# A change to a kernel

A Trainium2 kernel in Tile for eight cores. Each change is traced through the code before it is run; then its result is given, and at the end why.

## The inputs

From the reference program:

~~~python
kernel_name = 'mk_vit_tower_d1_tok_img512_r4_c966cf'
~~~

The reference program's inputs, by name, type and shape, before any split over the cores:

~~~text
x: bfloat16 [64, 3, 224, 224]
L0_tok_W: bfloat16 [128, 2352]
L0_tok_b: bfloat16 [128]
L0_tok_class_token: bfloat16 [1, 128]
L0_tok_pos_embed: bfloat16 [65, 128]
L0_attn_Wq: bfloat16 [128, 128]
L0_attn_bq: bfloat16 [128]
L0_attn_Wk: bfloat16 [128, 128]
L0_attn_bk: bfloat16 [128]
L0_attn_Wv: bfloat16 [128, 128]
L0_attn_bv: bfloat16 [128]
L0_attn_Wo: bfloat16 [128, 128]
L0_attn_bo: bfloat16 [128]
L0_ffn_ln_scale: bfloat16 [128]
L0_ffn_ln_bias: bfloat16 [128]
L0_ffn_shared_in_w: bfloat16 [512, 128]
L0_ffn_shared_out_w: bfloat16 [128, 256]
L0_ffn_shared_out_b: bfloat16 [128]
L0_ffn_expert_in_w: bfloat16 [512, 128]
L0_ffn_expert_out_weight: bfloat16 [8, 128, 256]
L0_ffn_expert_out_bias: bfloat16 [8, 128]
L0_ffn_group_gate_w: bfloat16 [2, 128]
L0_ffn_expert_gate_w: bfloat16 [8, 128]
L0_ffn_group_bias: bfloat16 [2]
L0_ffn_expert_bias: bfloat16 [8]
~~~

## The kernel

This version passes the check below.

~~~python
from concourse import mybir
import concourse.bass as bass
BF = mybir.dt.bfloat16
F32 = mybir.dt.float32
F32R = mybir.dt.float32r
ALU = mybir.AluOpType
ACT = mybir.ActivationFunctionType
AX = mybir.AxisListType
LN_EPS = 1e-5
NI = 4
NW = 2
SEQ = 65
L = NI * SEQ
NP = NI * 64
H = NI // 2
def input_shard_spec():
    return {"x": (("core_a", "core_b", "hbm"), None, None, None)}
def kernel(tc, ins, outs):
    nc = tc.nc
    x = ins["x"]
    out = outs[0]
    V, S, G, T = nc.vector, nc.scalar, nc.gpsimd, nc.tensor
    with tc.sbuf_pool(name="const", bufs=1) as cp, \
            tc.sbuf_pool(name="work", bufs=2) as wp, \
            tc.psum_pool(name="pwa", bufs=4) as pwa, \
            tc.psum_pool(name="pwk", bufs=1) as pwk, \
            tc.psum_pool(name="pwb", bufs=3) as pwb:
        def sml(shape, dt, name, w=0):
            return (pwa, pwb)[w].tile(shape, dt, name=name, tag="m")
        W = cp.tile([128, 128 * 56], BF, name="W")
        nc.sync.dma_start(out=W[:, :2352], in_=ins["L0_tok_W"][:, :])
        xt = [[cp.tile([128, H, 3584], BF, name=f"xt{w}{hf}") for hf in range(2)] for w in range(NW)]
        lsem = [tc.alloc_semaphore(f"load{k}") for k in range(4)]
        for w in range(NW):
            for hf in range(2):
                sem = lsem[2 * w + hf]
                with tc.tile_critical(name=f"loadx{w}{hf}", done={(sem, 16 * 3 * H): [xt[w][hf]]}):
                    for j in range(H):
                        for c in range(3):
                            nc.sync.dma_start(
                                out=xt[w][hf][64 * hf + 14 * c:64 * hf + 14 * (c + 1), j, :].rearrange("p (a b) -> p a b", a=8),
                                in_=x[w * NI + hf * H + j, c].rearrange("(a p e) w -> p a (e w)", a=8, e=2)).then_inc(sem, 16)
        ones = cp.tile([128, 128], BF, name="ones")
        V.memset(ones[:], 1.0)
        wz = cp.tile([128, 512], BF, name="wz")
        V.memset(wz[:].bitcast(F32), 0.0)
        vec = cp.tile([32, 128], BF, name="vec")
        V.memset(vec[:], 0.0)
        V.memset(W[:, 2352:3584].bitcast(F32), 0.0)
        V.memset(W[:, 3584 + 2352:].bitcast(F32), 0.0)
        ident = cp.tile([128, 128], BF, name="ident")
        G.memset(ident[:], 0.0)
        G.affine_select(out=ident[:], in_=ident[:], compare_op=ALU.not_equal, fill=1.0, base=0,
                        pattern=[[-1, 128]], channel_multiplier=1)
        wu = sml([128, 512], F32, "wu", 1)
        for k in range(9):
            T.matmul(wu[:], lhsT=ones[:], rhs=wz[:], start=True, stop=True)
        S.preload_act_table_set("natural_log_exp_and_others")
        onem = cp.tile([128, 128], BF, name="onem")
        V.memset(onem[:], 1.0 / 128)
        onem32 = cp.tile([128, 128], F32R, name="onem32")
        V.tensor_copy(onem32[:], onem[:])
        cmat = cp.tile([128, 128], BF, name="cmat")
        V.tensor_sub(cmat[:], ident[:], onem[:])
        cmat32 = cp.tile([128, 128], F32, name="cmat32")
        G.tensor_copy(cmat32[:], cmat[:])
        sel = cp.tile([128, 8], BF, name="sel")
        V.tensor_reduce(sel[:], ident[:].rearrange("p (r j) -> p j r", r=4)[:, 0:8, :], axis=AX.X, op=ALU.max)
        b16 = cp.tile([128, 8, 16], BF, name="b16")
        G.affine_select(out=b16[:], in_=ones[:].rearrange("p (a b) -> p a b", a=8), compare_op=ALU.is_ge, fill=0.0,
                        base=0, pattern=[[-16, 8], [0, 16]], channel_multiplier=1)
        G.affine_select(out=b16[:], in_=b16[:], compare_op=ALU.is_ge, fill=0.0,
                        base=15, pattern=[[16, 8], [0, 16]], channel_multiplier=-1)
        parm = cp.tile([128, 2], F32, name="parm")
        for p in range(2):
            V.reduce_sum(parm[:, p:p + 1], b16[:, p::2, 0], axis=AX.X)
        id64 = cp.tile([128, 64], BF, name="id64")
        V.tensor_add(id64[:], ident[:, 0:64], ident[:, 64:128])
        halfo = cp.tile([128, 2, 65], BF, name="halfo")
        V.memset(halfo[:], 0.0)
        V.memset(halfo[0:64, 0, :], 1.0)
        V.memset(halfo[64:128, 1, :], 1.0)
        oexp = cp.tile([65, 2, 2, 16], BF, name="oexp")
        V.memset(oexp[:], 0.0)
        for p in range(2):
            V.memset(oexp[:, p, p, :], 1.0)
        thr = cp.tile([128, 4, 4], F32, name="thr")
        V.memset(thr[:], -1e-37)
        G.affine_select(out=thr[:], in_=thr[:], compare_op=ALU.is_gt,
                        fill=0.0, base=0, pattern=[[1, 4], [-1, 4]], channel_multiplier=0)
        epsc = cp.tile([128, 3], F32, name="epsc")
        V.memset(epsc[:, 0:1], LN_EPS)
        V.memset(epsc[:, 1:2], LN_EPS * LN_EPS / (1.0 + LN_EPS))
        V.memset(epsc[:, 2:3], 1e-6)
        ones32 = cp.tile([1, 128], F32, name="ones32")
        V.memset(ones32[:], 1.0)
        pe = cp.tile([65, 128], BF, name="pe")
        wqkvo = cp.tile([128, 4, 128], BF, name="wqkvo")
        grow = cp.tile([1, 10], BF, name="grow")
        vec2 = cp.tile([32, 128], BF, name="vec2")
        V.memset(vec2[:], 0.0)
        G.dma_start(out=pe[:], in_=ins["L0_tok_pos_embed"][:, :])
        G.dma_start(out=vec[0:1, :], in_=ins["L0_tok_b"][:].unsqueeze(0))
        G.dma_start(out=vec[1:2, :], in_=ins["L0_tok_class_token"][:, :])
        for r, n in enumerate(["L0_attn_bq", "L0_attn_bk", "L0_attn_bv", "L0_attn_bo"]):
            G.dma_start(out=vec[2 + r:3 + r, :], in_=ins[n][:].unsqueeze(0))
        for r, n in enumerate(["L0_attn_Wq", "L0_attn_Wk", "L0_attn_Wv", "L0_attn_Wo"]):
            G.dma_start(out=wqkvo[:, r, :], in_=ins[n][:, :])
        for r, n in enumerate(["L0_ffn_ln_scale", "L0_ffn_ln_bias"]):
            G.dma_start(out=vec2[r:r + 1, :], in_=ins[n][:].unsqueeze(0))
        G.dma_start(out=vec2[2:4, :], in_=ins["L0_ffn_group_gate_w"][:, :])
        G.dma_start(out=vec2[4:12, :], in_=ins["L0_ffn_expert_gate_w"][:, :])
        G.dma_start(out=grow[:, 0:2], in_=ins["L0_ffn_group_bias"][:].unsqueeze(0))
        G.dma_start(out=grow[:, 2:10], in_=ins["L0_ffn_expert_bias"][:].unsqueeze(0))
        vex = [cp.tile([65, 2, NI, 4, 2, 16], BF, name=f"vex{w}") for w in range(NW)]
        for w in range(NW):
            V.memset(vex[w][:].rearrange("s p i r a d -> s (p i r a d)").bitcast(F32), 0.0)
        win = cp.tile([128, 2, 4, 128], BF, name="win")
        nc.sync.dma_start(out=win[:, 1], in_=ins["L0_ffn_expert_in_w"].rearrange("(a p) c -> p a c", p=128))
        nc.sync.dma_start(out=win[:, 0], in_=ins["L0_ffn_shared_in_w"].rearrange("(a p) c -> p a c", p=128))
        wex = cp.tile([128, 8, 256], BF, name="wex")
        nc.sync.dma_start(out=wex[:], in_=ins["L0_ffn_expert_out_weight"].rearrange("e c k -> c e k"))
        wso = cp.tile([128, 256], BF, name="wso")
        nc.sync.dma_start(out=wso[:], in_=ins["L0_ffn_shared_out_w"][:, :])
        borow = cp.tile([1, 128], BF, name="borow")
        G.dma_start(out=borow[:], in_=ins["L0_attn_bo"][:].unsqueeze(0))
        e8 = cp.tile([1, 9], BF, name="e8")
        V.memset(e8[:], 0.0)
        V.memset(e8[:, 8:9], 1.0)
        eb = cp.tile([9, 128], BF, name="eb")
        G.dma_start(out=eb[0:8, :], in_=ins["L0_ffn_expert_out_bias"][:, :])
        G.dma_start(out=eb[8:9, :], in_=ins["L0_ffn_shared_out_b"][:].unsqueeze(0))
        hT = [cp.tile([128, NI, SEQ], F32, name=f"hT{w}") for w in range(NW)]
        hb = [cp.tile([128, NI, SEQ], BF, name=f"hb{w}") for w in range(NW)]
        lo = [cp.tile([128, NI, SEQ], BF, name=f"lo{w}") for w in range(NW)]
        NC = NI * NW
        fl = [cp.tile([128, NP + (NC if w == NW - 1 else 0)], BF, name=f"fl{w}") for w in range(NW)]
        rsc = cp.tile([128, NC], F32, name="rsc")
        atc = cp.tile([128, NC], BF, name="atc")
        ats = [cp.tile([128, NI, SEQ], BF, name=f"at{w}") for w in range(NW)]
        qcm = cp.tile([128, 8], BF, name="qcm")
        cnt = []
        for w in range(NW):
            c_ = cp.tile([128, 3, 9], BF, name=f"cnt{w}")
            V.memset(c_[:, :, 8:9], 1.0)
            cnt.append(c_)
        mine = [cp.tile([128, 2 + w, 128], BF, name=f"mine{w}") for w in range(NW)]
        G.memset(mine[1][:, 2, :], 0.0)
        every = [cp.tile([128, 8, 2 + w, 128], BF, name=f"every{w}") for w in range(NW)]
        with tc.manual_schedule(engines={mybir.EngineType.PE}):
            V.tensor_copy(W[:, 3584:3584 + 2352], W[:, 0:2352])
            WT = cp.tile([128, 56, 128], BF, name="WT")
            Wv = W[:].rearrange("p (m s) -> p m s", s=56)
            for g in range(7):
                pt = sml([128, 8, 128], BF, "pt", g % 2)
                for u in range(8):
                    T.transpose(pt[:, u, :], Wv[:, :, g * 8 + u], ident[:])
                if g % 2:
                    S.copy(WT[:, g * 8:(g + 1) * 8, :], pt[:])
                else:
                    V.tensor_copy(WT[:, g * 8:(g + 1) * 8, :], pt[:])
            def tokens(w, chunk):
                tps = [sml([128, H, 64], F32, f"tok{hf}", w) for hf in range(2)]
                xv = [xt[w][hf][64 * hf:64 * hf + 42].rearrange("p i (a e x j) -> p i a e x j", a=8, e=2, x=8) for hf in range(2)]
                for s in range(56):
                    for hf in range(2):
                        T.matmul(tps[hf][:].rearrange("p i (a x) -> p i a x", a=8), lhsT=WT[64 * hf:64 * hf + 42, s, :],
                                 rhs=xv[hf][:, :, :, s // 28, :, s % 28], start=s == 0, stop=s == 55)
                    if (s + 1) % chunk == 0 and s != 55:
                        yield
                tokens_out(w, tps)
                yield
            def tokens_out(w, tps):
                for dst in (hb[w], hT[w]):
                    for hf in range(2):
                        V.scalar_tensor_tensor(out=dst[:, hf * H:(hf + 1) * H, 1:65], in0=tps[hf][:], scalar=colf[:, 0:1],
                                               in1=peT[:, 1:65].unsqueeze(1).broadcast_to([128, H, 64]), op0=ALU.add, op1=ALU.mult)
                G.tensor_sub(lo[w][:].rearrange("p i s -> p (i s)"), hT[w][:].rearrange("p i s -> p (i s)"), hb[w][:].rearrange("p i s -> p (i s)"))
            npair = NI // 2
            tokA = tokens(0, 28)
            next(tokA)
            pv = sml([128, 96], BF, "pv", 1)
            T.transpose(pv[:, 0:32], vec[:, :], ident[0:32, 0:32])
            colf = cp.tile([128, 32], F32, name="colf")
            V.tensor_copy(colf[:], pv[:, 0:32])
            pv2 = sml([128, 66], BF, "pv2", 1)
            T.transpose(pv2[:, 0:65], pe[:, :], ident[0:65, 0:65])
            peT = cp.tile([128, 65], BF, name="peT")
            V.tensor_copy(peT[:], pv2[:, 0:65])
            ccol = cp.tile([128, 1], F32, name="ccol")
            V.tensor_mul(ccol[:], colf[:, 1:2], peT[:, 0:1])
            for w in range(NW):
                V.tensor_copy(hb[w][:, :, 0], ccol[:].broadcast_to([128, NI]))
                G.tensor_copy(hT[w][:, :, 0], ccol[:].broadcast_to([128, NI]))
            next(tokA)
            wT = cp.tile([128, 4, 128], BF, name="wT")
            pt = sml([128, 4, 128], BF, "ptq", 1)
            for r in range(4):
                T.transpose(pt[:, r, :], wqkvo[:, r, :], ident[:])
            S.copy(wT[:], pt[:, 0:4, :])
            def prep():
                bvb = cp.tile([128, 2], BF, name="bvb")
                V.tensor_copy(bvb[:, 0:1], colf[:, 4:5])
                pb = sml([128, 16], F32, "pb", 1)
                T.matmul(pb[:, 0:1], lhsT=wT[:, 3, :], rhs=bvb[:, 0:1], start=True, stop=True)
                V.tensor_add(bo2[:], pb[:, 0:1], colf[:, 5:6])
                bv9 = cp.tile([128, 9], BF, name="bv9")
                V.memset(bv9[:], 0.0)
                V.tensor_copy(bv9[:, 8:9], bvb[:, 0:1])
                pe9 = sml([9, 128], F32, "pe9", 1)
                T.matmul(pe9[:], lhsT=bv9[:], rhs=wT[:, 3, :], start=True, stop=False)
                T.matmul(pe9[:], lhsT=e8[:], rhs=borow[:], start=False, stop=True)
                V.tensor_add(eb2[:], pe9[:], eb[:])
                wm = cp.tile([128, 1], F32, name="wm")
                V.reduce_sum(wm[:], wT[:, 3, :], axis=AX.X)
                V.tensor_scalar_mul(wm[:], wm[:], -1.0 / 128)
                wc = cp.tile([128, 128], F32, name="wc")
                V.tensor_scalar_add(wc[:], wT[:, 3, :], wm[:])
                V.tensor_copy(woc[:, 0, :], wc[:])
                V.tensor_sub(woc[:, 1, :], wc[:], woc[:, 0, :])
                yield
                cb = sml([128, 16], F32, "cb", 1)
                T.matmul(cb[:, 0:1], lhsT=cmat32[:], rhs=bo2[:], start=True, stop=True)
                V.tensor_copy(cbo[:], cb[:, 0:1])
                yield
                pw = sml([128, 32], BF, "pw", 1)
                T.transpose(pw[:], vec2[:, :], ident[0:32, 0:32])
                V.tensor_copy(col2[:], pw[:])
                V.tensor_scalar_mul(ls2[:], col2[:, 0:1], (1.0 + LN_EPS) ** -0.5)
                V.tensor_scalar_mul(gT32[:], col2[:, 2:12], ls2[:])
                pg = sml([1, 10], F32, "pg", 1)
                T.matmul(pg[:], lhsT=col2[:, 1:2], rhs=col2[:, 2:12], start=True, stop=True)
                V.tensor_add(grow32[:], pg[:], grow[:])
                gb = sml([128, 10], F32, "gb", 1)
                T.matmul(gb[:], lhsT=ones32[:], rhs=grow32[:], start=True, stop=True)
                V.tensor_copy(growb[:], gb[:])
                yield
            bo2 = cp.tile([128, 1], F32, name="bo2")
            eb2 = cp.tile([9, 128], BF, name="eb2")
            woc = cp.tile([128, 2, 128], BF, name="woc")
            cbo = cp.tile([128, 1], F32, name="cbo")
            col2 = cp.tile([128, 32], F32, name="col2")
            ls2 = cp.tile([128, 1], F32, name="ls2")
            gT32 = cp.tile([128, 10], F32, name="gT32")
            grow32 = cp.tile([1, 10], F32, name="grow32")
            growb = cp.tile([128, 10], F32, name="growb")
            mark = {}
            warm = pwk.tile([1, 512], F32, name="warm")
            def keep_warm(dep, n=1):
                for _ in range(n):
                    T.matmul(warm[:], lhsT=dep, rhs=wz[:], start=True, stop=True)
            def flat(t):
                return t[:].rearrange("p i s -> p (i s)")
            def attention(w):
                hbf = flat(hb[w])
                hc = sml([128, L], F32, "hc", w)
                T.matmul(hc[:], lhsT=cmat[:], rhs=hbf, start=True, stop=True)
                keep_warm(hbf[:, 0:1], w)
                yield
                sq = wp.tile([128, L], BF, name="sq")
                S.square(sq[:], hc[:])
                va = sml([128, L], F32, "va", w)
                T.matmul(va[:], lhsT=onem[:], rhs=sq[:], start=True, stop=True)
                keep_warm(sq[:, 0:1], w)
                yield
                rstd = wp.tile([128, L], F32, name="rstd")
                S.activation(rstd[:], va[:], ACT.Ln, bias=epsc[:, 0:1])
                S.activation(rstd[:], rstd[:], ACT.Exp, scale=-0.5)
                xn = wp.tile([128, NI, SEQ], BF, name="xn")
                xnf = flat(xn)
                V.tensor_mul(xnf, hc[:], rstd[:])
                kp = sml([128, L], F32, "kp", w)
                T.matmul(kp[:], lhsT=wT[:, 1, :], rhs=xnf, start=True, stop=True)
                qp = sml([128, L], F32, "qp", w)
                T.matmul(qp[:], lhsT=wT[:, 0, :], rhs=xnf, start=True, stop=True)
                keep_warm(xnf[:, 0:1], w)
                yield
                kr = wp.tile([128, NI, SEQ], BF, name="kr")
                krf = flat(kr)
                V.tensor_scalar(krf, kp[:], colf[:, 3:4], 0.0, op0=ALU.add, op1=ALU.max)
                qr = wp.tile([128, NI, SEQ], BF, name="qr")
                S.activation(flat(qr), qp[:], ACT.Relu, bias=colf[:, 2:3])
                vp = sml([65, NI, 4, 2, 16], F32, "vp", w)
                for i in range(NI):
                    T.matmul(vp[:, i].rearrange("p r a d -> p (r a d)"), lhsT=xn[:, i, :], rhs=wT[:, 2, :], start=True, stop=True)
                ks = sml([128, L], F32, "ks", w)
                T.matmul(ks[:], lhsT=b16[:].rearrange("p a b -> p (a b)"), rhs=krf, start=True, stop=True)
                keep_warm(krf[:, 0:1], 1)
                rk = wp.tile([128, NI, SEQ], F32, name="rk")
                S.activation(flat(rk), ks[:], ACT.Ln, bias=epsc[:, 2:3])
                S.activation(flat(rk), flat(rk), ACT.Exp, scale=-1.0)
                qx = wp.tile([128, NI, 2, 64], BF, name="qx")
                for p in range(2):
                    V.scalar_tensor_tensor(out=qx[:, :, p, :], in0=qr[:, :, 1:65], scalar=parm[:, p:p + 1], in1=rk[:, :, 1:65],
                                           op0=ALU.mult, op1=ALU.mult)
                if w == 0:
                    qc = wp.tile([128, 1], F32, name="qc")
                    V.tensor_mul(qc[:], qr[:, 0, 0:1], rk[:, 0, 0:1])
                    V.tensor_mul(qcm[:], b16[:, :, 0], qc[:].broadcast_to([128, 8]))
                for p in range(2):
                    S.copy(vex[w][:, p, :, :, p, :], vp[:, :, :, p, :])
                yield
                ngs = []
                for rp in range(2):
                    s1 = [sml([128, npair, 2, SEQ], F32, "s1", w) for _ in range(2)]
                    for pr in range(npair):
                        for a in range(2):
                            for r in range(2):
                                for hf in range(2):
                                    R = 32 * (2 * rp + r)
                                    T.matmul(s1[r][64 * hf:64 * hf + 64, pr, a], lhsT=qx[R:R + 32, 2 * pr + hf, a, :],
                                             rhs=kr[R:R + 32, 2 * pr + hf, :], start=True, stop=True)
                    keep_warm(qx[:, 0, 0, 0:1])
                    for r in range(2):
                        ngm = wp.tile([128, npair, 2], BF, name=f"ngm{2 * rp + r}")
                        V.tensor_reduce(ngm[:], s1[r][:], axis=AX.X, op=ALU.max, negate=True)
                        ngs.append(ngm)
                    yield
                P = wp.tile([65, 4, 2, NI, SEQ], BF, name="P")
                c1 = sml([8, NI, SEQ], F32, "c1", w)
                T.matmul(c1[:].rearrange("h i s -> h (i s)"), lhsT=qcm[:], rhs=krf, start=True, stop=True)
                ngc = wp.tile([8, NI], BF, name="ngc")
                V.tensor_reduce(ngc[:], c1[:], axis=AX.X, op=ALU.max, negate=True)
                for rp in range(2):
                    st = [sml([65, NI, 2, 64], F32, "st", w) for _ in range(2)]
                    for i in range(NI):
                        for r in range(2):
                            R = 32 * (2 * rp + r)
                            T.matmul(st[r][:, i], lhsT=kr[R:R + 32, i, :], rhs=qx[R:R + 32, i],
                                     start=i == 0, stop=False, skip_group_check=True)
                    for r in range(2):
                        for i in range(NI):
                            pr, a = divmod(i, 2)
                            T.matmul(st[r][:, 2 * pr:2 * pr + 2, a, :], lhsT=ngs[2 * rp + r][:, pr, a:a + 1].broadcast_to([128, SEQ]),
                                     rhs=ident[:].rearrange("p (h q) -> p h q", h=2), start=False, stop=i == NI - 1,
                                     skip_group_check=True)
                        S.activation(P[:, 2 * rp + r, :, :, 1:65], st[r][:].rearrange("s i a q -> s a i q"), ACT.Exp)
                    if rp == 0:
                        yield
                keep_warm(ngs[3][:, 0, 0:1])
                sc = sml([65, NI, 8], F32, "sc", w)
                for i in range(NI):
                    T.matmul(sc[:, i, :], lhsT=kr[:, i, :], rhs=qcm[:], start=True, stop=False, skip_group_check=True)
                    T.matmul(sc[:, i, :], lhsT=ngc[:, i:i + 1].broadcast_to([8, SEQ]), rhs=ident[0:8, 0:8], start=False, stop=True,
                             skip_group_check=True)
                S.activation(P[:, :, :, :, 0].rearrange("s r a i -> s (r a) i"), sc[:].rearrange("s i h -> s h i"), ACT.Exp)
                yield
                den = sml([128, NI, SEQ], F32, "den", w)
                av = sml([128, NI, SEQ], F32, "av", w)
                for p in range(2):
                    for r in range(4):
                        T.matmul(den[32 * r:32 * r + 32], lhsT=oexp[:, p].rearrange("s a d -> s (a d)"), rhs=P[:, r, p],
                                 start=p == 0, stop=p == 1, tile_position=(0, 32 * r), skip_group_check=True)
                for i in range(NI):
                    for p in range(2):
                        for r in range(4):
                            T.matmul(av[32 * r:32 * r + 32, i, :], lhsT=vex[w][:, p, i, r].rearrange("s a d -> s (a d)"), rhs=P[:, r, p, i, :],
                                     start=p == 0, stop=p == 1, tile_position=(0, 32 * r), skip_group_check=True)
                yield
                dn = wp.tile([128, L], F32, name="dn")
                S.activation(dn[:], flat(den), ACT.Ln)
                S.activation(dn[:], dn[:], ACT.Exp, scale=-1.0)
                at = ats[w]
                V.tensor_mul(flat(at), flat(av), dn[:])
                G.tensor_copy(atc[:, w * NI:(w + 1) * NI], at[:, :, 0])
                yield
            def ffn(w):
                last = w == NW - 1
                M = NP + (NC if last else 0)
                at, f_ = ats[w], fl[w]
                opc = sml([128, NI, SEQ], F32, "opc", w)
                T.matmul(flat(opc), lhsT=cmat[:], rhs=flat(hb[w]), start=True, stop=False)
                T.matmul(flat(opc), lhsT=cmat[:], rhs=flat(lo[w]), start=False, stop=False)
                for k in range(2):
                    T.matmul(flat(opc), lhsT=woc[:, k, :], rhs=flat(at), start=False, stop=k == 1)
                keep_warm(at[:, 0, 0:1], 3)
                sq2 = wp.tile([128, L], F32R, name="sq2")
                S.activation(sq2[:], flat(opc), ACT.Square, bias=cbo[:])
                va2 = sml([128, L], F32, "va2", w)
                T.matmul(va2[:], lhsT=onem32[:], rhs=sq2[:], start=True, stop=True)
                yield
                rs2 = wp.tile([128, NP], F32, name="rs2")
                rt = wp.tile([128, NI, SEQ], F32, name="rt")
                S.activation(flat(rt), va2[:], ACT.Ln, bias=epsc[:, 1:2])
                e_ = S.activation(flat(rt), flat(rt), ACT.Exp, scale=-0.5)
                if last:
                    mark["rt"] = e_.ins if hasattr(e_, "ins") else e_
                    with tc.issue_after(mark["rt"]):
                        S.preload_act_table_set("exp_and_others")
                V.scalar_tensor_tensor(out=rs2[:].rearrange("p (i s) -> p i s", i=NI), in0=opc[:, :, 1:65], scalar=cbo[:],
                                       in1=rt[:, :, 1:65], op0=ALU.add, op1=ALU.mult)
                V.tensor_scalar(f_[:, 0:NP], rs2[:], ls2[:], col2[:, 1:2], op0=ALU.mult, op1=ALU.add)
                cl = slice(w * NI, (w + 1) * NI)
                V.scalar_tensor_tensor(out=rsc[:, cl], in0=opc[:, :, 0], scalar=cbo[:], in1=rt[:, :, 0], op0=ALU.add, op1=ALU.mult)
                V.tensor_scalar(fl[NW - 1][:, NP + w * NI:NP + (w + 1) * NI], rsc[:, cl], ls2[:], col2[:, 1:2],
                                op0=ALU.mult, op1=ALU.add)
                tt = [(slice(0, NP, 2), 128), (slice(1, NP, 2), 128)]
                if last:
                    tt.append((slice(NP, M), NC))
                nt = len(tt)
                lg = sml([128, 3, 10], F32, "lg", w)
                gg = [wp.tile([128, 2, M], BF, name=f"g{u}") for u in range(2)]
                def swiglu(u, j, late=last):
                    a = sml([128, M], F32, "a", w)
                    T.matmul(a[:], lhsT=winT[:, 4 * u + j, :], rhs=f_[:], start=True, stop=True)
                    b = sml([128, M], F32, "b", w)
                    T.matmul(b[:], lhsT=winT[:, 4 * u + 2 + j, :], rhs=f_[:], start=True, stop=True)
                    ab = wp.tile([128, M], BF, name="ab")
                    if late:
                        sg = wp.tile([128, M], BF, name="sg")
                        with tc.issue_after(mark["rt"]):
                            S.activation(sg[:], a[:], ACT.Tanh, scale=0.5)
                        V.scalar_tensor_tensor(out=ab[:], in0=sg[:], scalar=1.0, in1=a[:], op0=ALU.add, op1=ALU.mult)
                    else:
                        th = wp.tile([128, M], F32, name="th")
                        sg = wp.tile([128, M], BF, name="sg")
                        S.activation(th[:], a[:], ACT.Exp, scale=-1.0)
                        V.tensor_scalar(th[:], th[:], 1.0, 1e18, op0=ALU.add, op1=ALU.min)
                        S.activation(th[:], th[:], ACT.Ln, scale=0.5)
                        S.activation(sg[:], th[:], ACT.Exp, scale=-1.0)
                        V.tensor_mul(ab[:], sg[:], a[:])
                    V.tensor_mul(gg[u][:, j], ab[:], b[:])
                if last:
                    rscr = wp.tile([128, 128 // NC, NC], F32, name="rscr")
                    G.tensor_copy(rscr[:], rsc[:].unsqueeze(1).broadcast_to([128, 128 // NC, NC]))
                    g8 = wp.tile([128, 2, 32 // NC, NC], BF, name="g8")
                for t in range(nt):
                    lt = rscr[:].rearrange("p a b -> p (a b)") if t == 2 else rs2[:, tt[t][0]]
                    T.matmul(lg[:, t, :], lhsT=lt, rhs=gT32[:], start=True, stop=True)
                keep_warm(f_[:, 0:1], 3)
                lgs = wp.tile([128, nt, 10], F32, name="lgs")
                V.tensor_add(lgs[:], lg[:, 0:nt, :], growb[:].unsqueeze(1).broadcast_to([128, nt, 10]))
                swiglu(1, 0)
                yield
                ev = lgs[:, :, 2:10].rearrange("p t (g e) -> p t g e", g=2)
                ind = wp.tile([128, nt, 2], F32, name="ind")
                V.tensor_tensor(ind[:, :, 0], lgs[:, :, 0], lgs[:, :, 1], ALU.is_ge)
                V.tensor_tensor(ind[:, :, 1], lgs[:, :, 1], lgs[:, :, 0], ALU.is_gt)
                m1 = wp.tile([128, nt, 2], F32, name="m1")
                V.tensor_reduce(m1[:], ev, axis=AX.X, op=ALU.max)
                ex = wp.tile([128, nt, 2, 4], F32, name="ex")
                V.tensor_sub(ex[:], ev, m1[:].unsqueeze(3).broadcast_to([128, nt, 2, 4]))
                S.activation(ex[:], ex[:], ACT.Exp)
                rank = wp.tile([128, nt * 2, 4], F32, name="rank")
                gm = wp.tile([128, nt * 2, 4, 4], F32, name="gm")
                ec = wp.tile([128, nt * 2, 4], F32, name="ec")
                G.tensor_copy(ec[:].rearrange("p (t g) e -> p t g e", g=2), ev)
                ej = ec[:].unsqueeze(2).broadcast_to([128, nt * 2, 4, 4])
                ei = ec[:].unsqueeze(3).broadcast_to([128, nt * 2, 4, 4])
                G.tensor_sub(gm[:], ej, ei)
                V.tensor_tensor(gm[:], gm[:], thr[:].unsqueeze(1).broadcast_to([128, nt * 2, 4, 4]), ALU.is_gt)
                V.tensor_reduce(rank[:], gm[:], axis=AX.X, op=ALU.add)
                cw = cnt[w]
                indb = ind[:].unsqueeze(3).broadcast_to([128, nt, 2, 4])
                rk4 = rank[:].rearrange("p (t g) e -> p t g e", g=2)
                cwv = cw[:, 0:nt, 0:8].rearrange("p t (g e) -> p t g e", g=2)
                V.scalar_tensor_tensor(out=cwv, in0=rk4, scalar=2.0, in1=indb, op0=ALU.is_lt, op1=ALU.mult)
                wz2 = wp.tile([128, 2, nt, 2, 4], F32, name="wz2")
                G.tensor_mul(wz2[:, 0], ex[:], indb)
                V.tensor_mul(wz2[:, 1], ex[:], cwv)
                zd = wp.tile([128, 2, nt], F32, name="zd")
                V.tensor_reduce(zd[:].rearrange("p k t -> p (k t)"), wz2[:].rearrange("p k t g e -> p (k t) (g e)"), axis=AX.X, op=ALU.add)
                d = wp.tile([128, nt], F32, name="d")
                V.scalar_tensor_tensor(out=d[:], in0=zd[:, 0], scalar=1e-8, in1=zd[:, 1], op0=ALU.mult, op1=ALU.add)
                V.reciprocal(d[:], d[:])
                comb = wp.tile([128, nt, 8], F32, name="comb")
                V.tensor_mul(comb[:], wz2[:, 1].rearrange("p t g e -> p t (g e)"), d[:].unsqueeze(2).broadcast_to([128, nt, 8]))
                swiglu(1, 1)
                yield
                cT = wp.tile([9, 3, 128], BF, name="cT")
                pc = sml([9, 3, 128], BF, "pc", w)
                for t, (sl, m) in enumerate(tt):
                    T.transpose(pc[:, t, 0:m], cw[0:m, t, :], ident[0:m, 0:m])
                V.tensor_copy(cT[:, 0:2, :], pc[:, 0:2, :])
                if last:
                    V.tensor_copy(cT[:, 2, 0:NI * NW], pc[:, 2, 0:NI * NW])
                swiglu(0, 0, True)
                yield
                prs = []
                for t, (sl, m) in enumerate(tt):
                    pr_ = wp.tile([128, 8, 128], BF, name=f"pr{t}")
                    if t == 2:
                        G.tensor_copy(g8[:], gg[1][:, :, sl].unsqueeze(2).broadcast_to([128, 2, 32 // NC, NC]))
                        y = sml([128, 4, 128], F32, "y", w)
                        for e4 in range(2):
                            for kc in range(2):
                                R = 64 * e4 + 32 * kc
                                T.matmul(y[R:R + 32], lhsT=g8[:, kc].rearrange("p a b -> p (a b)"),
                                         rhs=exT[:, kc, 4 * e4:4 * e4 + 4, :], start=True, stop=True,
                                         tile_position=(0, R), skip_group_check=True)
                        cs = wp.tile([128, 4], F32, name="cs")
                        for e4 in range(2):
                            G.tensor_copy(cs[64 * e4:64 * e4 + 64], comb[64 * e4:64 * e4 + 64, t, 4 * e4:4 * e4 + 4])
                        V.tensor_mul(pr_[:, 0:4], y[:], cs[:].unsqueeze(2).broadcast_to([128, 4, 128]))
                        prs.append(pr_)
                        continue
                    for e4 in range(2):
                        y = sml([128, 4, 128], F32, "y", w)
                        for kc in range(2):
                            T.matmul(y[:], lhsT=gg[1][:, kc, sl], rhs=exT[:, kc, 4 * e4:4 * e4 + 4, :],
                                     start=kc == 0, stop=kc == 1)
                        if e4 == 0:
                            V.tensor_mul(pr_[:, 0:4], y[:], comb[:, t, 0:4].unsqueeze(2).broadcast_to([128, 4, 128]))
                        else:
                            for e in range(4, 8):
                                S.mul(pr_[:, e, :], y[:, e - 4, :], comb[:, t, e:e + 1])
                    prs.append(pr_)
                    if t == 0:
                        swiglu(0, 1, True)
                    yield
                for t, (sl, m) in enumerate(tt):
                    f = sml([128, 128], F32, "f", w)
                    T.matmul(f[0:m], lhsT=cT[:, t, 0:m], rhs=eb2[:], start=True, stop=False)
                    if t == 2:
                        T.matmul(f[0:m], lhsT=hb[0][:, 0, 0:1].broadcast_to([128, NC]), rhs=ident[:], start=False, stop=False)
                        T.matmul(f[0:m], lhsT=atc[:], rhs=wT[:, 3, :], start=False, stop=False)
                    else:
                        for src, mat in ((hb[w], ident[:]), (at, wT[:, 3, :])):
                            for i in range(NI):
                                T.matmul(f[32 * i:32 * i + 32], lhsT=src[:, i, 1 + t::2], rhs=mat, start=False, stop=False,
                                         tile_position=(0, 32 * i), skip_group_check=True)
                    for kc in range(2):
                        T.matmul(f[0:m], lhsT=gg[0][:, kc, sl], rhs=soT[:, kc, :], start=False, stop=False)
                    if t == 2:
                        for e in range(4):
                            T.matmul(f[0:m], lhsT=sel[:], rhs=prs[t][:, e, :], start=False, stop=e == 3)
                    else:
                        for e in range(8):
                            T.matmul(f[:], lhsT=ident[:], rhs=prs[t][:, e, :], start=False, stop=e == 7)
                    dst = mine[w][0:m, t, :]
                    if t % 2:
                        V.tensor_copy(dst, f[0:m])
                    else:
                        S.copy(dst, f[0:m])
                    yield
            winT = cp.tile([128, 8, 128], BF, name="winT")
            soT = cp.tile([128, 2, 128], BF, name="soT")
            exT = cp.tile([128, 2, 8, 128], BF, name="exT")
            def ffn_weights():
                for u in (1, 0):
                    pt = sml([128, 4, 128], BF, "pt", 1)
                    for r in range(4):
                        T.transpose(pt[:, r, :], win[:, u, r, :], ident[:])
                    S.copy(winT[:, 4 * u:4 * u + 2], pt[:, 0:2])
                    V.tensor_scalar_mul(winT[:, 4 * u + 2:4 * u + 4], pt[:, 2:4], 0.5)
                    yield
                for kc in range(2):
                    for e4 in range(2):
                        pt = sml([128, 4, 128], BF, "pt", 1)
                        for e in range(4):
                            T.transpose(pt[:, e, :], wex[:, 4 * e4 + e, kc * 128:(kc + 1) * 128], ident[:])
                        (V.tensor_copy if e4 else S.copy)(exT[:, kc, 4 * e4:4 * e4 + 4], pt[:])
                        yield
                pt = sml([128, 2, 128], BF, "pt", 1)
                for r in range(2):
                    T.transpose(pt[:, r, :], wso[:, r * 128:(r + 1) * 128], ident[:])
                S.copy(soT[:], pt[:])
                yield
            def chain(*gs):
                for g_ in gs:
                    yield from g_
            wa = chain(attention(0), ffn(0))
            wb = chain(attention(1), ffn(1))
            fb = chain(tokens(1, 14))
            for _ in range(3):
                next(wa)
                next(fb)
            for _ in fb:
                pass
        fill = chain(prep(), ffn_weights())
        ov = out.rearrange("(r b) s c -> r b s c", r=8)
        def gather(w):
            with tc.collective(replica_groups=[list(range(8))], shared_outs=[every[w][:]], sems=1) as cc:
                (recv,) = cc.sems
                cc.remote_dma_broadcast_einops(every[w][:], mine[w][:], remote_sem=recv, repeat="R p a f -> S p R a f")
                cc.wait_inc(recv, 16, acquire=[every[w][:]])
            for i in range(NI):
                b = w * NI + i
                (nc.sync if b % 2 or w == 0 else S).dma_start(
                    out=ov[:, b, 1:65, :].rearrange("r (p e) c -> p r (e c)", e=2),
                    in_=every[w][32 * i:32 * i + 32, :, 0:2, :].rearrange("p r a c -> p r (a c)"))
        def step(g_, n=1):
            for _ in range(n):
                next(g_, None)
        for _ in range(7):
            step(wa)
            step(wb)
            step(fill)
        for _ in range(3):
            step(wa)
            step(fill)
            step(wb)
        step(wb, 2)
        for _ in range(20):
            step(wa)
            step(fill)
            step(wb)
        for w in range(NW):
            gather(w)
        S.dma_start(out=ov[:, :, 0, :].rearrange("r b c -> b r c"), in_=every[1][0:8, :, 2, :])
~~~

## The check

Each version is built for the chip and then run in the instruction-level simulator with its race detector on. The run must end, and the outputs must be finite and agree with the reference within bounds. A version can fail by a data race, a semaphore race, a deadlock, NaN or inf, wrong values, a read of memory that it has not written, or a refusal by the build. The simulator fills memory that was never written with NaN and refuses most reads of bytes that still belong to an earlier tile. Tile gives a tile its slot at its first write; tiles of one tag take their slots in the order in which the code first writes them, while other ready work may be reordered; a deadlock over slots is found when the kernel is built.

## Change 1, to the kernel above

~~~diff
--- before.py
+++ after.py
@@ -1,5 +1,7 @@
 from concourse import mybir
 import concourse.bass as bass
+from concourse.libnrt import PhysicalAddress
+from concourse.replica_groups import get_dma_mask_from_physical, logical_to_physical_core_id
 BF = mybir.dt.bfloat16
 F32 = mybir.dt.float32
 F32R = mybir.dt.float32r
@@ -570,10 +572,18 @@
         fill = chain(prep(), ffn_weights())
         ov = out.rearrange("(r b) s c -> r b s c", r=8)
         def gather(w):
-            with tc.collective(replica_groups=[list(range(8))], shared_outs=[every[w][:]], sems=1) as cc:
+            with tc.collective(replica_groups=[list(range(8))], shared_outs=[every[w][:]], sems=1,
+                               alternate_barrier_sems=True) as cc:
                 (recv,) = cc.sems
-                cc.remote_dma_broadcast_einops(every[w][:], mine[w][:], remote_sem=recv, repeat="R p a f -> S p R a f")
-                cc.wait_inc(recv, 16, acquire=[every[w][:]])
+                for arm in tc.SwitchCoreId([mybir.EngineType.Pool], n=128):
+                    rank = arm.logical % 8
+                    me = [logical_to_physical_core_id(arm.logical - rank + r) for r in range(8)]
+                    masks = [get_dma_mask_from_physical(p, me[0]) for p in me]
+                    dst = PhysicalAddress.from_phys(me[0])
+                    cc.remote_dma(every[w][:, rank], mine[w][:], remote_sem=recv, dma_engine_mask=masks[rank],
+                                  pid=dst.pnc, routing_id=dst.rid)
+                    if rank == 0:
+                        cc.wait_inc(recv, sum(m.bit_count() for m in masks), acquire=[every[w][:]])
             for i in range(NI):
                 b = w * NI + i
                 (nc.sync if b % 2 or w == 0 else S).dma_start(
~~~

### Trace

1. The diff has two hunks.
 - Hunk 1 adds two imports, `PhysicalAddress` and the pair `get_dma_mask_from_physical`, `logical_to_physical_core_id`. It touches no buffer.
 - Hunk 2, opening: `tc.collective` gains `alternate_barrier_sems=True`; `shared_outs=[every[w][:]]` and `sems=1` stay.
 - Hunk 2, body: the broadcast to all eight cores becomes one `cc.remote_dma` per core inside `for arm in tc.SwitchCoreId([mybir.EngineType.Pool], n=128)`. The write goes to `every[w][:, rank]`, the source is `mine[w][:]`, and the destination core is `me[0]`.
 - Hunk 2, wait: `cc.wait_inc` now stands under `if rank == 0`, with a count summed from mask bits instead of 16.
 - No PSUM bank, pool tag or tile shape changes. The output DMAs after the collective are unchanged.

2. Shapes of the new transfer. `every[w]` is `[128, 8, 2 + w, 128]` BF, so `every[w][:, rank]` is `[128, 2 + w, 128]`, and `mine[w]` is `[128, 2 + w, 128]` BF. For w=0 this is 2*128*2 = 512 bytes per partition on both sides, and for w=1 it is 768. Both operands are SBUF with one dtype, so no cast is asked for. Slot `rank` runs from 0 to 7, inside the extent of 8.

3. Is each source written before it is sent? For w=0 the ffn writes `mine[0][0:128, t, :]` for t=0 and t=1, which is all of it. For w=1, t=0 and t=1 have m=128, and t=2 has m=NC=8, so rows 8 to 127 of slice 2 come from `G.memset(mine[1][:, 2, :], 0.0)`. The source is complete, and these writes precede `gather` in the code.

4. Arms by hand. At `arm.logical` 0, rank = 0, `me` holds the physical ids of logical 0 to 7, and `dst` is physical(0). At `arm.logical` 3, rank = 3, `logical - rank + r` again gives 0 to 7, and `dst` is again physical(0). At `arm.logical` 127, rank = 7, the group is 120 to 127 and `dst` is physical(120). Only one arm is taken per core. `masks[rank]` is the mask from the core's own physical id to `me[0]`, so index and destination agree.

5. Does the wait on rank 0 meet its count? Rank 0 receives eight transfers, its own included, each with `dma_engine_mask=masks[rank]`. The wait is `sum(m.bit_count() for m in masks)`, taken over the same eight masks. If each engine in a mask posts one increment, as the Trainium skill's DMA page describes for participating engines, the total matches. With two engines per sender it is 16, the old constant. How `remote_dma` counts increments is not printed, but the sum follows the masks that the senders use. Nothing here shows a shortfall on rank 0.

6. Does a wait hang on ranks 1 to 7? Their arms contain no `wait_inc`, and no one increments `recv` on them. There is no wait to starve, so no hang follows on the printed lines.

7. Can the second collective's increments be taken for the first's? Ranks 1 to 7 do not wait for data in `gather(0)`, so they may run into `gather(1)` while rank 0 is still waiting. `cc.sems` is drawn per collective, and `alternate_barrier_sems=True` by its name gives successive entry barriers different semaphores. A sender of w=1 would have to pass the barrier of `gather(1)`, which rank 0 joins on its Pool queue after its arm of `gather(0)`. The barrier's body is not shown, so this is a residual doubt and not a finding.

8. Memory order on rank 0. The eight writes fall in disjoint slots 0 to 7 of `every[w]`. The wait carries `acquire=[every[w][:]]`, and the output DMAs read `every[w][32 * i:32 * i + 32, :, 0:2, :]` after it. All of `every[0]` and `every[1]` is filled on rank 0, so rank 0's output is whole: for w=0, four DMAs with b = 0 to 3; for w=1, four with b = 4 to 7; and the class row from `every[1][0:8, :, 2, :]`.

9. Who writes `every[w]` on rank 3? A search of the code finds its allocation `every = [cp.tile(...)]`, no memset, and formerly the broadcast, in which each core's `mine` reached every core. The new send has `pid=dst.pnc, routing_id=dst.rid` with `dst` made from `me[0]` in every arm. On rank 3 the local name `every[w][:, rank]` only gives the address; the bytes land on rank 0. Rank 3 therefore does not receive even its own slot.

10. Who reads `every[w]` on rank 3? The loop `for i in range(NI)` is outside `SwitchCoreId`, so it runs on every core. With w=0, i=0, `nc.sync.dma_start(out=ov[:, 0, 1:65, :]..., in_=every[0][0:32, :, 0:2, :])` reads 32 partitions of all eight slots. The middle trip i=2 reads partitions 64 to 95, and the last, i=3, partitions 96 to 127. For w=1 the same happens, and the final `S.dma_start` reads `every[1][0:8, :, 2, :]`. None of those bytes has a writer on ranks 1 to 7.

11. Does the build notice? `shared_outs=[every[w][:]]` declares the tile as written by the collective, so the tile has a writer in the traced program and gets a slot. The bytes are in the `bufs=1` pool `cp` under a name of their own, so they do not belong to an earlier tile and the refusal for old bytes does not apply. They are never-written memory, which the simulator holds as NaN, and a plain DMA moves it into `out`.

12. Does any line spare ranks 1 to 7 from being judged? `out = outs[0]` has no shard declaration, only `x` does, and `ov` splits the full batch by `r=8` on every core. The passing code gave each core the whole result. Whether the check looks at the outputs of all eight cores or at one is not printed. If only rank 0's output counted and DMA reads of NaN were tolerated, the result would be right.

13. Weighing. Rank 0 closes on its summed count and its acquire. The entry barrier is an unproved but plausible guard. The firm finding is that seven cores copy `every[w]` to their outputs with nothing having written it, on every schedule. It should be met as NaN in the outputs of ranks 1 to 7, with an explicit unwritten-read report as the nearest alternative. The forecast is NaN, with a pass remaining possible if only rank 0's copy is compared.

Verdict before the run: it produces NaN or inf (chance of passing: 36 in 100).

### Result

The version read memory that it had not written, or went out of bounds.

~~~text
concourse.bass_interp.WorkerFailure: Worker process crashed during simulation: 3 (exit code 1), 4 (exit code 1), 8 (exit code 1)
Worker 3 raised RuntimeError: Attempt to read data for sbuf tensor every0_271 (id: 57) accessed memory that's uninitialized
(The other workers' errors are in this exception's `raised`, and on stderr.)
~~~

## Why change 1 failed

Another version passed the same check. Against the failing version:

~~~diff
--- before.py
+++ after.py
@@ -149,6 +149,8 @@
         mine = [cp.tile([128, 2 + w, 128], BF, name=f"mine{w}") for w in range(NW)]
         G.memset(mine[1][:, 2, :], 0.0)
         every = [cp.tile([128, 8, 2 + w, 128], BF, name=f"every{w}") for w in range(NW)]
+        for w in range(NW):
+            G.memset(every[w][:].rearrange("p r a c -> p (r a c)").bitcast(F32), 0.0)
         with tc.manual_schedule(engines={mybir.EngineType.PE}):
             V.tensor_copy(W[:, 3584:3584 + 2352], W[:, 0:2352])
             WT = cp.tile([128, 56, 128], BF, name="WT")
~~~

The message says that a read of SBUF tensor `every0_271`, in worker 3, met uninitialized memory. Every arm of the switch computes `dst = PhysicalAddress.from_phys(me[0])`, so all eight sends of `mine[0]` land in rank 0's `every[0]`. The earlier `cc.remote_dma_broadcast_einops(...)` pushed each core's `mine[w]` to all eight cores, and that made the unchanged output loop safe.

That loop stands outside the switch. On ranks 1 to 7, `nc.sync.dma_start(... in_=every[w][32 * i:32 * i + 32, :, 0:2, :]...)` still runs, first for `w` = 0, on a tile that nothing wrote there. Only rank 0's arm announces a count; the join pads the other arms up to it, so the reads are released, not hung. The first reader is likely the `i` = 0 DMA; the message names the tensor, not the instruction.

Deciding rule, from the message: a plain DMA's read of never-written SBUF is refused; in this code the only reads of `every[w]` are the output DMAs. The repair's `G.memset(every[w][:]...bitcast(F32), 0.0)` writes all slots first. It silences the check without delivering data: ranks 1 to 7 now export zeros, and that version passed, so their copies were evidently not compared. By the code, rank 0's data does not depend on those reads, so on a chip the other cores would only copy leftover bytes to their own outputs. Not run on a chip.

The trace in hindsight. The place and cause were right, the manner was not. Steps 9 and 10 decided it: no writer of `every[w]` on ranks 1 to 7, yet every core reads it.

Step 11, "a plain DMA moves it into `out`", is false: the read itself was refused. Step 13, "met as NaN in the outputs", fails with it. Its "a pass remaining possible if only rank 0's copy is compared" is false too: the refused read ends the run before any output is compared.

Step 6, "There is no wait to starve", is false: the join pads these arms up to rank 0's total, so the later reads do wait, for a count that is met.

Step 7, "while rank 0 is still waiting", is loose: `cc.wait_inc` itself holds no engine here; later accesses of `every[w]` are among what waits.

Steps 5, 7 and 12 left doubts on unprinted code. The passing version keeps those lines, so rank 0's count, the barrier and the uncompared outputs are settled for the simulator.

To carry over. When a broadcast to all cores becomes a gather onto one, check every read of the receive buffer that still runs on all cores: the others need their own writer or no read.
